# A change to a kernel

A Trainium2 kernel in Tile for eight cores. Each change is traced through the code before it is run; then its result is given, and at the end why.

## The inputs

From the reference program:

~~~python
kernel_name = 'mk_seq_preln_d1_jaxref_r4_1d669d'
~~~

The reference program's inputs, by name, type and shape, before any split over the cores:

~~~text
L0_attn_x: bfloat16 [8, 1024, 256]
L0_attn_ln_g: bfloat16 [256]
L0_attn_ln_b: bfloat16 [256]
L0_attn_W_in: bfloat16 [256, 1024]
L0_attn_conv_w: bfloat16 [512, 1, 4]
L0_attn_conv_b: bfloat16 [512]
L0_attn_W_xproj: bfloat16 [512, 96]
L0_attn_W_dt: bfloat16 [64, 512]
L0_attn_b_dt: bfloat16 [512]
L0_attn_A_log: bfloat16 [512, 16]
L0_attn_D_param: bfloat16 [512]
L0_attn_W_out: bfloat16 [512, 256]
L0_ffn_Wg: bfloat16 [256, 8]
L0_ffn_bg: bfloat16 [8]
L0_ffn_W1: bfloat16 [8, 256, 512]
L0_ffn_b1: bfloat16 [8, 512]
L0_ffn_W2: bfloat16 [8, 512, 256]
L0_ffn_b2: bfloat16 [8, 256]
L0_ffn_gamma: bfloat16 [256]
L0_ffn_beta: bfloat16 [256]
~~~

## The kernel

This version passes the check below.

~~~python
import contextlib
from concourse import mybir
from concourse.masks import make_identity
F = mybir.ActivationFunctionType
A = mybir.AluOpType
BF = mybir.dt.bfloat16
F32 = mybir.dt.float32
ET = mybir.EngineType
TCS = [256, 256, 256, 128, 128]
NCH = len(TCS)
OFF = [sum(TCS[:i]) for i in range(NCH)]
NTS = [t // 128 for t in TCS]
SPU = [512 // t for t in TCS]
UPK = [16 // k for k in SPU]
NUS = [4 * k for k in UPK]
QUICK = [False, False, True, True, True]
GU = [sum(NUS[:i]) for i in range(NCH + 1)]
NST = 16
SEQ = 1024
EPS = 1e-5
def input_shard_spec():
    return {"L0_attn_x": (("core_a", "core_b", "hbm"), None, None)}
def kernel(tc, ins, outs):
    nc = tc.nc
    V, S, P, T = nc.vector, nc.scalar, nc.gpsimd, nc.tensor
    out = outs[0]
    p = {k.replace("L0_", ""): v for k, v in ins.items()}
    x = p["attn_x"]
    events = []
    def at(t, f, *a):
        events.append((t, len(events), f, a))
    with contextlib.ExitStack() as es:
        cst = es.enter_context(tc.sbuf_pool(name="cst", bufs=1))
        sb = es.enter_context(tc.sbuf_pool(name="sb", bufs=2))
        ps = es.enter_context(tc.psum_pool(name="ps", bufs=1))
        def mm():
            return ps.tile([128, 512], F32, name="mm", tag="mm", bufs=3)
        xt = cst.tile([128, 8, 256], BF, name="xt")
        xv = x[0, :, :].rearrange("(b q) d -> q b d", q=128)
        Win = cst.tile([128, 2, 1024], BF, name="Win")
        winv = p["attn_W_in"][:, :].rearrange("(k q) n -> q k n", q=128)
        rows = cst.tile([16, 128], BF, name="rows")
        cwr = sb.tile([1, 2048], BF, name="cwr", tag="dg", bufs=4)
        nk = cst.tile([128, 512], BF, name="nk")
        V.memset(nk[:], -1.0 / 256)
        nc.sync.dma_start(out=xt[:, 0:2, :], in_=xv[:, 0:2, :])
        nc.scalar.dma_start(out=Win[:, :, 0:512], in_=winv[:, :, 0:512])
        nc.sync.dma_start(out=cwr[:], in_=p["attn_conv_w"][:, :, :].rearrange("a b c -> b (a c)"))
        r0 = 0
        rowidx = {}
        for nm, ap, eng in (("g", p["attn_ln_g"], nc.sync), ("b", p["attn_ln_b"], nc.sync), ("cb", p["attn_conv_b"], nc.scalar), ("bdt", p["attn_b_dt"], nc.sync), ("D", p["attn_D_param"], nc.sync)):
            k = ap.shape[0] // 128
            eng.dma_start(out=rows[r0:r0 + k, :], in_=ap[:].rearrange("(k q) -> k q", q=128))
            rowidx[nm] = r0
            r0 += k
        nc.scalar.dma_start(out=Win[:, :, 512:], in_=winv[:, :, 512:])
        Alog = cst.tile([128, 4, NST], BF, name="Alog")
        nc.gpsimd.dma_start(out=Alog[:], in_=p["attn_A_log"][:, :].rearrange("(k q) n -> q k n", q=128))
        Wxp = cst.tile([128, 4, 96], BF, name="Wxp")
        nc.sync.dma_start(out=Wxp[:], in_=p["attn_W_xproj"][:, :].rearrange("(k q) n -> q k n", q=128))
        Wdt = cst.tile([64, 512], BF, name="Wdt")
        nc.sync.dma_start(out=Wdt[:], in_=p["attn_W_dt"][:, :])
        nc.sync.dma_start(out=xt[:, 2:8, :], in_=xv[:, 2:8, :])
        I = cst.tile([128, 128], BF, name="I")
        I2 = cst.tile([128, 128, 2], BF, name="I2")
        ones = cst.tile([1, 128], BF, name="ones")
        mhalf = cst.tile([128, 16], F32, name="mhalf")
        zz = cst.tile([128, 8], F32, name="zz")
        sel = cst.tile([8, 8, 128], BF, name="sel")
        sel1 = cst.tile([8, 8, 128], BF, name="sel1")
        vec = cst.tile([128, 16], F32, name="vec")
        cws = sb.tile([128, 4, 512], BF, name="cws", tag="Cb", bufs=4)
        dD = cst.tile([128, 4, 128], BF, name="dD")
        Wc = [cst.tile([128, 2, 512], BF, name=f"Wc{k}") for k in range(4)]
        u = cst.tile([128, 4, SEQ], BF, name="u")
        z = cst.tile([128, 4, SEQ], BF, name="z")
        dl = cst.tile([128, 4, SEQ], BF, name="dl")
        hT = cst.tile([128, 2, 4 + SEQ], BF, name="hT")
        xr = cst.tile([128, 8, 256], BF, name="xr")
        h = cst.tile([128, 8, 256], BF, name="h")
        Bt = cst.tile([128, 8, 16], BF, name="Bt")
        Aneg = cst.tile([128, 4, NST], F32, name="Aneg")
        bs = cst.tile([128, 8, 6], F32, name="bs")
        mv = cst.tile([128, 8, 2], F32, name="mv")
        q = cst.tile([128, 2, 8], F32, name="q")
        qk = cst.tile([128, 4, 8], F32, name="qk")
        cdram = nc.dram_tensor("cdram", [NST, SEQ], BF)
        st = [dict() for _ in range(NCH)]
        W = {}
        def col(nm, i):
            return vec[:, rowidx[nm] + i:rowidx[nm] + i + 1]
        def consts0():
            V.memset(mhalf[:], -0.5)
            V.memset(zz[:], 0.0)
            V.memset(ones[:], 1.0)
            V.memset(hT[:, :, 0:4], 0.0)
            make_identity(nc, I[:])
        at(-5.0, consts0)
        def warm(n):
            pt = ps.tile([128, 512], F32, name="acc", tag="acc", bufs=1)
            for i in range(n):
                T.matmul(pt[:], lhsT=nk[:, 0:128], rhs=nk[:], start=True, stop=True)
        def vecs():
            pr = mm()
            T.matmul(pr[:, 0:16], lhsT=rows[:, :], rhs=I[:16, :16], start=True, stop=True)
            V.tensor_copy(vec[:], pr[:, 0:16])
        def cwp(k):
            pt = mm()
            T.matmul(pt[:], lhsT=ones[:], rhs=cwr[:].rearrange("o (c k) -> o k c", k=4)[:, k, :], start=True, stop=True)
            S.activation(cws[:, k, :], pt[:], F.Copy)
        def wcmul(i):
            k, kt = i // 2, i % 2
            (P if i in (3, 5) else V).tensor_tensor(Wc[k][:, kt, :], Win[:, kt, 0:512], cws[:, k, :], A.mult)
        def late_loads(after):
            def ld(name, shape, src):
                t = cst.tile(shape, BF, name=name)
                i = nc.sync.dma_start(out=t[:], in_=src)
                tc.add_manual_dep(i.ins, after.ins.name, mybir.DependencyInfo(mybir.DependencyClass.Sync, mybir.DependencyReason.DATA), reason="late load")
                W[name] = t
            ld("b1", [8, 512], p["ffn_b1"][:, :])
            ld("Wout", [128, 4, 256], p["attn_W_out"][:, :].rearrange("(k q) n -> q k n", q=128))
            ld("Wg", [128, 2, 8], p["ffn_Wg"][:, :].rearrange("(k q) n -> q k n", q=128))
            ld("b2", [8, 256], p["ffn_b2"][:, :])
            ld("gam", [128, 256], p["ffn_gamma"][:].rearrange("(a d) -> a d", a=1).broadcast_to([128, 256]))
            ld("bet", [128, 256], p["ffn_beta"][:].rearrange("(a d) -> a d", a=1).broadcast_to([128, 256]))
            ld("bg", [1, 8], p["ffn_bg"][:].rearrange("(a d) -> a d", a=1))
            ld("W1", [128, 8, 2, 512], p["ffn_W1"][:, :, :].rearrange("e (k q) f -> q e k f", q=128))
            ld("W2", [128, 8, 4, 256], p["ffn_W2"][:, :, :].rearrange("e (k q) f -> q e k f", q=128))
        def lateconst():
            V.tensor_copy(I2[:], I[:].rearrange("q (t o) -> q t o", o=1).broadcast_to([128, 128, 2]))
            P.tensor_scalar(sel[:], I[0:8, 0:8].rearrange("q (e o) -> q e o", o=1).broadcast_to([8, 8, 128]), 1.0 / 256, None, A.mult)
            P.tensor_copy(sel1[:], I[0:8, 0:8].rearrange("q (e o) -> q e o", o=1).broadcast_to([8, 8, 128]))
            for k in range(4):
                P.tensor_scalar(dD[:, k, :], I[:], col("D", k), None, A.mult)
        def w1fold(e):
            pt = mm()
            T.matmul(pt[:], lhsT=nk[:, 0:128], rhs=W["W1"][:, e, 0, :], start=True, stop=False)
            T.matmul(pt[:], lhsT=nk[:, 0:128], rhs=W["W1"][:, e, 1, :], start=False, stop=False)
            T.matmul(pt[:], lhsT=sel[:, e, :], rhs=W["b1"][:, :], start=False, stop=True)
            vb = sb.tile([128, 512], BF, name="vb", bufs=2)
            S.activation(vb[:], pt[:], F.Copy)
            return vb
        def w1fold2(e, cell):
            nc.gpsimd.dma_start(out=W["W1"][:, e, :, :], in_=cell[e][:].rearrange("q (o f) -> q o f", o=1).broadcast_to([128, 2, 512]), accum_op=A.add)
        def pstat(lo, hi):
            for b in range(lo, hi):
                V.bn_stats(bs[:, b, :], xt[:, b, :])
            for b in range(lo, hi):
                V.bn_aggr(mv[:, b, :], bs[:, b, :])
            V.tensor_scalar(q[:, 0, lo:hi], mv[:, lo:hi, 1], 1.0 + EPS, EPS * EPS, A.mult, A.add)
            P.tensor_tensor(q[:, 0, lo:hi], q[:, 0, lo:hi], mhalf[:, :hi - lo], A.pow)
        def pq1(lo, hi):
            V.tensor_scalar(q[:, 1, lo:hi], mv[:, lo:hi, 1], EPS, None, A.add)
            P.tensor_tensor(q[:, 1, lo:hi], q[:, 1, lo:hi], mhalf[:, :hi - lo], A.pow)
        def ph(lo, hi):
            V.scalar_tensor_tensor(qk[:, 0, lo:hi], mv[:, lo:hi, 0], -1.0, q[:, 0, lo:hi], A.mult, A.mult)
            for b in range(lo, hi):
                i = V.tensor_scalar(h[:, b, :], xt[:, b, :], q[:, 0, b:b + 1], qk[:, 0, b:b + 1], A.mult, A.add)
            return i
        def pxr(lo, hi):
            V.tensor_scalar(qk[:, 1, lo:hi], q[:, 1, lo:hi], 1.0, None, A.add)
            V.scalar_tensor_tensor(qk[:, 2, lo:hi], mv[:, lo:hi, 0], -1.0, q[:, 1, lo:hi], A.mult, A.mult)
            for b in range(lo, hi):
                V.tensor_scalar(xr[:, b, :], xt[:, b, :], qk[:, 1, b:b + 1], qk[:, 2, b:b + 1], A.mult, A.add)
        def phT(c, cell):
            pt = mm()
            for k in range(2):
                for b in range(2):
                    T.matmul(pt[:, k * 256 + b * 128:k * 256 + (b + 1) * 128], lhsT=h[:, 2 * c + b, k * 128:(k + 1) * 128], rhs=I[:], start=True, stop=True)
            cell["hT", c] = pt
        def phT2(c, cell):
            for k in range(2):
                V.tensor_scalar(hT[:, k, 4 + c * 256:260 + c * 256], cell["hT", c][:, k * 256:(k + 1) * 256], col("g", k), col("b", k), A.mult, A.add)
        def pu(c, kp, cell):
            pt = mm()
            t0 = c * 256
            for kk in range(2):
                k = 2 * kp + kk
                i = 0
                for tap in range(4):
                    for kt in range(2):
                        T.matmul(pt[:, kk * 256:(kk + 1) * 256], lhsT=Wc[tap][:, kt, k * 128:(k + 1) * 128], rhs=hT[:, kt, 1 + tap + t0:257 + tap + t0], start=i == 0, stop=i == 7)
                        i += 1
            cell["u", c, kp] = pt
        def pu2(c, kp, cell, func):
            for kk in range(2):
                k = 2 * kp + kk
                S.activation(u[:, k, c * 256:(c + 1) * 256], cell["u", c, kp][:, kk * 256:(kk + 1) * 256], func, bias=col("cb", k))
        def pz(c, kp, cell):
            pt = mm()
            for kk in range(2):
                k = 2 * kp + kk
                for kt in range(2):
                    T.matmul(pt[:, kk * 256:(kk + 1) * 256], lhsT=Win[:, kt, 512 + k * 128:512 + (k + 1) * 128], rhs=hT[:, kt, 4 + c * 256:260 + c * 256], start=kt == 0, stop=kt == 1)
            cell["z", c, kp] = pt
        def pz2(c, kp, cell, func):
            S.activation(z[:, 2 * kp:2 * kp + 2, c * 256:(c + 1) * 256], cell["z", c, kp][:].rearrange("q (k t) -> q k t", k=2), func)
        def pdbc(c, cell):
            ts = slice(c * 256, (c + 1) * 256)
            pt = mm()
            for k in range(4):
                T.matmul(pt[:96, :256], lhsT=Wxp[:, k, :], rhs=u[:, k, ts], start=k == 0, stop=k == 3)
            pb = mm()
            for b in range(2):
                for k in range(4):
                    T.matmul(pb[:, b * 16:(b + 1) * 16], lhsT=u[:, k, c * 256 + b * 128:c * 256 + (b + 1) * 128], rhs=Wxp[:, k, 64:80], start=k == 0, stop=k == 3)
            cell["dbc", c], cell["pB", c] = pt, pb
        def pdbc2(c, cell):
            ts = slice(c * 256, (c + 1) * 256)
            dbc = sb.tile([96, 256], BF, name="dbc")
            V.tensor_copy(dbc[:], cell["dbc", c][:96, :256])
            V.tensor_copy(Bt[:, 2 * c:2 * c + 2, :], cell["pB", c][:, :32].rearrange("q (b n) -> q b n", n=16))
            cell["dbcs", c] = dbc
            nc.sync.dma_start(out=cdram[:, ts], in_=dbc[80:96, :])
        def pdt(c, kp, cell):
            pt = mm()
            for kk in range(2):
                k = 2 * kp + kk
                T.matmul(pt[:, kk * 256:(kk + 1) * 256], lhsT=Wdt[:, k * 128:(k + 1) * 128], rhs=cell["dbcs", c][0:64, :], start=True, stop=True)
            cell["dt", c, kp] = pt
        def pdt2(c, kp, cell, func):
            for kk in range(2):
                k = 2 * kp + kk
                S.activation(dl[:, k, c * 256:(c + 1) * 256], cell["dt", c, kp][:, kk * 256:(kk + 1) * 256], func, bias=col("bdt", k))
        def aneg():
            S.activation(Aneg[:], Alog[:], F.Exp)
        def aneg2():
            V.tensor_scalar(Aneg[:], Aneg[:], -1.0, None, A.mult)
        def q0(c):
            d = st[c]
            o, n = OFF[c], TCS[c]
            d["du"] = sb.tile([128, 4, 256], BF, name="du", bufs=1)
            d["duT"] = sb.tile([128, 2, 512], BF, name="duT")
            V.tensor_tensor(d["du"][:, :, :n], dl[:, :, o:o + n], u[:, :, o:o + n], A.mult)
        def qT(c, b):
            d = st[c]
            pt = mm()
            for k in range(4):
                T.matmul(pt[:, k * 128:(k + 1) * 128], lhsT=d["du"][:, k, b * 128:(b + 1) * 128], rhs=I[:], start=True, stop=True)
            d["pT", b] = pt
        def qT2(c, b):
            if c == 0 and b == 0:
                V.tensor_copy(st[c]["duT"][:, b, :], st[c]["pT", b][:])
            else:
                S.activation(st[c]["duT"][:, b, :], st[c]["pT", b][:], F.Copy)
        def qg(c, b, lo=0, hi=8):
            if lo == 0:
                st[c].setdefault("dg", {})[b] = sb.tile([128, 8, 128, 2], BF, name="dg", tag="dg", bufs=4)
            V.tensor_tensor(
                st[c]["dg"][b][:, lo:hi], I2[:].rearrange("q t (o l) -> q o t l", o=1).broadcast_to([128, hi - lo, 128, 2]),
                Bt[:, OFF[c] // 128 + b, 2 * lo:2 * hi].rearrange("q (h o l) -> q h o l", o=1, l=2).broadcast_to([128, hi - lo, 128, 2]), A.mult)
        def qa0(c):
            a0 = sb.tile([128, 4, NST], F32, name="a0")
            V.tensor_tensor(a0[:], Aneg[:], dl[:, :, OFF[c]:OFF[c] + 1].broadcast_to([128, 4, NST]), A.mult)
            st[c]["a0"] = a0
        def qa1(c):
            S.activation(st[c]["a0"][:], st[c]["a0"][:], F.Exp)
        def qC(c):
            n = TCS[c]
            w = 2048 // n
            st[c]["Cb"] = []
            for j in range(16 // w):
                t = sb.tile([128, 2048], BF, name="Cb", tag="Cb", bufs=4)
                nc.sync.dma_start(out=t[:].rearrange("q (n t) -> q n t", t=n), in_=cdram[w * j:w * j + w, OFF[c]:OFF[c] + n].rearrange("(a n) t -> a n t", a=1).broadcast_to([128, w, n]))
                st[c]["Cb"].append(t)
        NR = 12
        def un(c, i):
            return i // UPK[c], SPU[c] * (i % UPK[c])
        def sbegin(c):
            d = st[c]
            d["carry"] = sb.tile([128, 4, NST], BF, name="carry")
            d["yz"] = sb.tile([128, 4, 256], BF, name="yz")
            if c == 0:
                pairs = [cst.tile([128, 1024], BF, name=f"rg{i}") for i in range(NR // 2)]
                W["ring"] = [pairs[i // 2][:, i % 2 * 512:i % 2 * 512 + 512] for i in range(NR)]
                for t in pairs:
                    V.memset(t[:].rearrange("q (n t) -> q n t", n=4)[:, :, 0:1], 0.0)
                fl = [xt[:].rearrange("q b d -> q (b d)")[:, i * 1024:(i + 1) * 1024] for i in range(2)]
                fl += [w[:].rearrange("q k c -> q (k c)") for w in Wc] + [Win[:, i, :] for i in range(2)] + [hT[:, i, 0:1024] for i in range(2)]
                W["a34"] = fl + [t[:] for t in pairs]
        def sexp(c, i):
            k, n0 = un(c, i)
            n = TCS[c]
            if c == 3:
                a = W["a34"][i]
                for j in range(4):
                    S.activation(a.rearrange("q (h s t) -> q h s t", h=2, t=128)[:, :, j, 1:], dl[:, k, OFF[c]:OFF[c] + 256].rearrange("q (h t) -> q h t", t=128)[:, :, 1:], F.Exp, scale=Aneg[:, k, n0 + j:n0 + j + 1])
                S.activation(a.rearrange("q (s t) -> q s t", t=128)[:, :, 0:1], zz[:].rearrange("q (n o) -> q n o", o=1), F.Copy)
                return
            a = W["ring"][(GU[c] + i) % NR].rearrange("q (n t) -> q n t", t=n)
            for j in range(SPU[c]):
                S.activation(a[:, j, 1:], dl[:, k, OFF[c] + 1:OFF[c] + n], F.Exp, scale=Aneg[:, k, n0 + j:n0 + j + 1])
        def scorr(c, k):
            st[c]["corr", k] = sb.tile([128, NST], BF, name="corr")
            P.tensor_tensor(st[c]["corr", k][:], st[c]["a0"][:, k, :], st[c - 1]["carry"][:, k, :], A.mult)
        def sm(c, i):
            d = st[c]
            k, n0 = un(c, i)
            m = ps.tile([128, 512], F32, name="m", tag="m", bufs=3)
            ops = []
            for j in range(SPU[c]):
                for b in range(NTS[c]):
                    n = n0 + j
                    ops.append((j * TCS[c] + b * 128, 128, d["duT"][:, b, k * 128:(k + 1) * 128], d["dg"][b][:, n // 2, :, n % 2]))
                if c > 0:
                    ops.append((j * TCS[c], 1, I[:], d["corr", k][:, n0 + j:n0 + j + 1]))
            for jj, (o, wd, lt, rh) in enumerate(ops):
                T.matmul(m[:, o:o + wd], lhsT=lt, rhs=rh, start=jj == 0, stop=jj == len(ops) - 1, skip_group_check=True)
            d["m", i] = m
        def sscan(c, i):
            d = st[c]
            if i % 4 == 0:
                d["s", i // 4] = sb.tile([128, 4, 512], BF, name="s", bufs=3)
            if c < 3:
                V.tensor_tensor_scan(d["s", i // 4][:, i % 4, :], W["ring"][(GU[c] + i) % NR], d["m", i][:], 0.0, A.mult, A.add)
            else:
                V.tensor_tensor_scan(d["s", i // 4][:, i % 4, :], W["a34"][i][:, (c - 3) * 512:(c - 2) * 512], d["m", i][:], 0.0, A.mult, A.add)
        def sr(c, i):
            d = st[c]
            k, n0 = un(c, i)
            n = TCS[c]
            r = sb.tile([128, 512], BF, name="r", bufs=6)
            eng = V if (i % 8 == 5 and c == 0) or (c == NCH - 1 and i in (11, 13, 15)) else P
            o = n0 * n % 2048
            eng.tensor_tensor(r[:], d["s", i // 4][:, i % 4, :], d["Cb"][n0 * n // 2048][:, o:o + 512], A.mult)
            d["r", i] = r
            if i % 4 == 3 and c + 1 < NCH:
                lo = SPU[c] * (i // 4 * 4 % UPK[c])
                P.tensor_copy(d["carry"][:, k, lo:lo + 4 * SPU[c]], d["s", i // 4][:].rearrange("q a (n t) -> q (a n) t", t=n)[:, :, n - 1])
        def sy(c, i):
            d = st[c]
            k, n0 = un(c, i)
            n, g = TCS[c], SPU[c]
            if i % 16 == 0:
                d["y"] = ps.tile([128, 512], F32, name="y", tag="y", bufs=1)
                for e in range(g):
                    T.matmul(d["y"][:, e * n:(e + 1) * n], lhsT=dD[:, k + e, :], rhs=u[:, k + e, OFF[c]:OFF[c] + n], start=e == 0, stop=False, skip_group_check=True)
            for j in range(g):
                T.matmul(d["y"][:, (k % g) * n:(k % g + 1) * n], lhsT=I[:], rhs=d["r", i][:, j * n:(j + 1) * n], start=False, stop=i % 16 == 15 and j == g - 1, skip_group_check=True)
        def syz(c, kp):
            d = st[c]
            n, g = TCS[c], SPU[c]
            V.tensor_tensor(d["yz"][:, g * kp:g * kp + g, :n], d["y"][:].rearrange("q (k t) -> q k t", k=g), z[:, g * kp:g * kp + g, OFF[c]:OFF[c] + n], A.mult)
        def ln_stats(c, src):
            d = st[c]
            NT, n = NTS[c], TCS[c]
            b_ = sb.tile([128, 2, 6], F32, name="bst2")
            m_ = sb.tile([128, 2, 2], F32, name="mv2")
            d["lq"] = sb.tile([128, 2, 2], F32, name="lq")
            d["lm"] = m_
            for b in range(NT):
                V.bn_stats(b_[:, b, :], src(b))
            for b in range(NT):
                V.bn_aggr(m_[:, b, :], b_[:, b, :])
            V.tensor_scalar(d["lq"][:, 0, :NT], m_[:, :NT, 1], EPS, None, A.add)
            P.tensor_tensor(d["lq"][:, 0, :NT], d["lq"][:, 0, :NT], mhalf[:, :NT], A.pow)
        def ln_nb(c):
            d = st[c]
            NT, n = NTS[c], TCS[c]
            V.scalar_tensor_tensor(d["lq"][:, 1, :NT], d["lm"][:, :NT, 0], -1.0, d["lq"][:, 0, :NT], A.mult, A.mult)
        def m1(c):
            d = st[c]
            NT, n = NTS[c], TCS[c]
            pt = mm()
            for b in range(NT):
                o = pt[:, b * 256:(b + 1) * 256]
                for k in range(4):
                    T.matmul(o, lhsT=d["yz"][:, k, b * 128:(b + 1) * 128], rhs=W["Wout"][:, k, :], start=k == 0, stop=False)
                T.matmul(o, lhsT=I[:], rhs=xr[:, OFF[c] // 128 + b, :], start=False, stop=True)
            d["p1"] = pt
        def m1b(c):
            d = st[c]
            NT, n = NTS[c], TCS[c]
            d["x2"] = sb.tile([128, 2, 256], F32, name="x2", bufs=1)
            S.activation(d["x2"][:].rearrange("q b d -> q (b d)")[:, :NT * 256], d["p1"][:, :NT * 256], F.Copy)
        def m2(c):
            d = st[c]
            NT, n = NTS[c], TCS[c]
            d["xf"] = sb.tile([128, 2, 256], BF, name="xf")
            d["x2b"] = sb.tile([128, 2, 256], BF, name="x2b")
            for b in range(NT):
                if c < NCH - 1:
                    S.activation(d["xf"][:, b, :], d["x2"][:, b, :], F.Identity, scale=d["lq"][:, 0, b:b + 1], bias=d["lq"][:, 1, b:b + 1])
                else:
                    V.tensor_scalar(d["xf"][:, b, :], d["x2"][:, b, :], d["lq"][:, 0, b:b + 1], d["lq"][:, 1, b:b + 1], A.mult, A.add)
            P.tensor_tensor(d["x2b"][:, :NT], d["x2"][:, :NT], W["bet"][:].rearrange("q (o d) -> q o d", o=1).broadcast_to([128, NT, 256]), A.add)
        def m3(c):
            d = st[c]
            NT, n = NTS[c], TCS[c]
            pt = mm()
            for k in range(2):
                for b in range(NT):
                    T.matmul(pt[:, k * n + b * 128:k * n + (b + 1) * 128], lhsT=d["xf"][:, b, k * 128:(k + 1) * 128], rhs=I[:], start=True, stop=True)
            d["p3"] = pt
        def m3b(c):
            d = st[c]
            NT, n = NTS[c], TCS[c]
            d["xfT"] = sb.tile([128, 2, 256], BF, name="xfT")[:, :, :n]
            d["xfp"] = sb.tile([128, 2, 256], BF, name="xfp")[:, :, :n]
            if c < NCH - 1:
                S.activation(d["xfT"], d["p3"][:, :2 * n].rearrange("q (k t) -> q k t", k=2), F.Copy)
            else:
                V.tensor_copy(d["xfT"], d["p3"][:, :2 * n].rearrange("q (k t) -> q k t", k=2))
            S.activation(d["xfp"], d["p3"][:, :2 * n].rearrange("q (k t) -> q k t", k=2), F.Copy, bias=1.0)
        def m4(c):
            d = st[c]
            NT, n = NTS[c], TCS[c]
            pt = mm()
            for b in range(NT):
                for k in range(2):
                    T.matmul(pt[:, b * 8:b * 8 + 8], lhsT=d["xfT"][:, k, b * 128:(b + 1) * 128], rhs=W["Wg"][:, k, :], start=k == 0, stop=False)
                T.matmul(pt[:, b * 8:b * 8 + 8], lhsT=ones[:], rhs=W["bg"][:], start=False, stop=True)
            d["p4"] = pt
        def m4b(c):
            d = st[c]
            NT, n = NTS[c], TCS[c]
            nt = NT
            lg = sb.tile([128, 2, 8], F32, name="lg")[:, :nt]
            top = sb.tile([128, 2, 8], F32, name="top")[:, :nt]
            d["lg"], d["top"] = lg, top
            d["ex"] = sb.tile([128, 2, 8], F32, name="ex")[:, :nt]
            V.tensor_copy(lg, d["p4"][:, :nt * 8].rearrange("q (b e) -> q b e", e=8))
            for b in range(nt):
                V.max(top[:, b, :], lg[:, b, :])
            V.tensor_tensor(d["ex"], lg, top[:, :, 0:1].broadcast_to([128, nt, 8]), A.subtract)
        def m4e(c):
            d = st[c]
            S.activation(d["ex"], d["ex"], F.Exp)
        def m4c(c):
            d = st[c]
            NT, n = NTS[c], TCS[c]
            nt = NT
            w = sb.tile([128, 2, 8], F32, name="w")[:, :nt]
            sm_ = sb.tile([128, 2, 1], F32, name="sm")[:, :nt]
            d["wb"] = sb.tile([128, 2, 8], BF, name="wb")[:, :nt]
            V.tensor_tensor(w, d["lg"], d["top"][:, :, 1:2].broadcast_to([128, nt, 8]), A.is_ge)
            V.tensor_tensor(w, w, d["ex"], A.mult)
            V.reduce_sum(sm_, w, axis=mybir.AxisListType.X)
            V.reciprocal(sm_, sm_[:])
            V.tensor_tensor(d["wb"], w, sm_.broadcast_to([128, nt, 8]), A.mult)
        def m5(c):
            d = st[c]
            NT, n = NTS[c], TCS[c]
            pw = mm()
            for b in range(NT):
                T.matmul(pw[:8, b * 128:(b + 1) * 128], lhsT=d["wb"][:, b, :], rhs=I[:], start=True, stop=True)
            d["pw"] = pw
        def m5b(c):
            d = st[c]
            NT, n = NTS[c], TCS[c]
            d["wT"] = sb.tile([8, 256], BF, name="wT")[:, :n]
            V.tensor_copy(d["wT"], d["pw"][:8, :n])
            if not QUICK[c]:
                dr = nc.dram_tensor(f"wdram{c}", [8, n], BF)
                nc.sync.dma_start(out=dr[:, :], in_=d["wT"])
                d["wB"] = sb.tile([128, 8, 256], BF, name="wB", bufs=1)[:, :, :n]
                nc.sync.dma_start(out=d["wB"], in_=dr[:, :].rearrange("(o e) t -> o e t", o=1).broadcast_to([128, 8, n]))
        def m6(c):
            d = st[c]
            NT, n = NTS[c], TCS[c]
            tag = "acc" if c < NCH - 1 else "y"
            d["acc"] = ps.tile([128, 512], F32, name=tag, tag=tag, bufs=1)
            for b in range(NT):
                o = d["acc"][:, b * 256:(b + 1) * 256]
                T.matmul(o, lhsT=d["wT"][:, b * 128:(b + 1) * 128], rhs=W["b2"][:], start=b == 0, stop=False, skip_group_check=True)
                T.matmul(o, lhsT=I[:], rhs=d["xf"][:, b, :], start=False, stop=False, skip_group_check=True)
        def wsel(c, e):
            n, g = TCS[c], SPU[c]
            pt = mm()
            for j in range(g):
                T.matmul(pt[:, j * n:(j + 1) * n], lhsT=sel1[:, e + j, :], rhs=st[c]["wT"], start=True, stop=True)
                st[c]["ws", e + j] = pt[:, j * n:(j + 1) * n]
        def mxe(c, e):
            d = st[c]
            n = TCS[c]
            xe = sb.tile([128, 2, 256], BF, name="xe", bufs=3)
            src = d["ws", e] if QUICK[c] else d["wB"][:, e, :]
            V.tensor_tensor(xe[:, :, :n], d["xfp"], src.rearrange("q (a t) -> q a t", a=1).broadcast_to([128, 2, n]), A.mult)
            d["xe", e] = xe
        def mw1(c, e, fp):
            d = st[c]
            n, g = TCS[c], SPU[c]
            pt = mm() if c < NCH - 1 or e % 2 else ps.tile([128, 512], F32, name="m", tag="m", bufs=3)
            for ff in range(g):
                fi = g * fp + ff
                for kt in range(2):
                    T.matmul(pt[:, ff * n:(ff + 1) * n], lhsT=W["W1"][:, e, kt, fi * 128:(fi + 1) * 128], rhs=d["xe", e][:, kt, :n], start=kt == 0, stop=kt == 1)
            d["ph", e, fp] = pt
        def mrelu(c, e, fp):
            d = st[c]
            hh = sb.tile([128, 512], BF, name="hh", bufs=4)
            if (c == NCH - 1 and e % 2):
                V.tensor_scalar(hh[:], d["ph", e, fp][:], 0.0, None, A.max)
            else:
                S.activation(hh[:], d["ph", e, fp][:], F.Relu)
            d["hh", e, fp] = hh
        def mw2(c, e, fp):
            d = st[c]
            n, g = TCS[c], SPU[c]
            last = e == 7 and fp == 4 // g - 1
            for b in range(NTS[c]):
                for ff in range(g):
                    T.matmul(d["acc"][:, b * 256:(b + 1) * 256], lhsT=d["hh", e, fp][:, ff * n + b * 128:ff * n + (b + 1) * 128], rhs=W["W2"][:, e, g * fp + ff, :], start=False, stop=last and b == NTS[c] - 1 and ff == g - 1, skip_group_check=True)
        def m9(c):
            d = st[c]
            NT, n = NTS[c], TCS[c]
            o = sb.tile([128, 2, 256], BF, name="o")
            d["o"] = o
            for b in range(NT):
                if c < NCH - 1:
                    S.activation(o[:, b, :], d["acc"][:, b * 256:(b + 1) * 256], F.Identity, scale=d["lq"][:, 0, b:b + 1], bias=d["lq"][:, 1, b:b + 1])
                else:
                    V.tensor_scalar(o[:, b, :], d["acc"][:, b * 256:(b + 1) * 256], d["lq"][:, 0, b:b + 1], d["lq"][:, 1, b:b + 1], A.mult, A.add)
        def m10(c):
            d = st[c]
            NT, n = NTS[c], TCS[c]
            o = d["o"]
            E = P if c < NCH - 1 else V
            E.tensor_tensor(o[:, :NT], o[:, :NT], W["gam"][:].rearrange("q (o d) -> q o d", o=1).broadcast_to([128, NT, 256]), A.mult)
            E.tensor_tensor(o[:, :NT], o[:, :NT], d["x2b"][:, :NT], A.add)
        def gather(c):
            d = st[c]
            NT, n = NTS[c], TCS[c]
            ev = sb.tile([128, 4096], BF, name="ev", bufs=1)[:, :8 * NT * 256].rearrange("q (r f) -> q r f", r=8)
            with tc.collective(replica_groups=[list(range(8))], shared_outs=[ev], sems=1) as cc:
                (recv,) = cc.sems
                cc.remote_dma_broadcast_einops(ev, d["o"][:].rearrange("q b d -> q (b d)")[:, :NT * 256], remote_sem=recv, repeat="R p f -> S p R f")
                cc.wait_inc(recv, 16, acquire=[ev])
            for b in range(NT):
                for hf in range(2 if c == NCH - 1 else 1):
                    w = 8 if c < NCH - 1 else 4
                    (nc.scalar if hf else nc.sync).dma_start(
                        out=out[hf * w:hf * w + w, OFF[c] + b * 128:OFF[c] + (b + 1) * 128, :].rearrange("r q d -> q r d"), in_=ev[:, hf * w:hf * w + w, b * 256:(b + 1) * 256])
        cell = {}
        at(-4.9, warm, 8)
        for k in range(4):
            at(-4.8 + .01 * k, cwp, k)
        at(-4.7, aneg)
        at(-4.6, pstat, 0, 2)
        def phf():
            late_loads(ph(0, 2))
        at(-4.5, phf)
        at(-4.4, vecs)
        at(-4.3, phT, 0, cell)
        at(-4.25, warm, 7)
        at(-3.84, aneg2)
        for i in range(8):
            at(-4.2 + 0.01 * i + (.2 if i > 3 else 0), wcmul, i)
        at(-4.1, phT2, 0, cell)
        at(-3.85, lateconst)
        for kp in range(2):
            at(-3.8 + .2 * kp, pu, 0, kp, cell)
            at(-3.7 + .2 * kp, pu2, 0, kp, cell, F.Silu)
        at(-3.2, pdbc, 0, cell)
        at(-3.15, pdbc2, 0, cell)
        for kp in range(2):
            at(-3.1 + .1 * kp, pdt, 0, kp, cell)
            at(-3.05 + .1 * kp, pdt2, 0, kp, cell, F.Softplus)
        at(-2.9, qC, 0)
        at(-2.8, qg, 0, 0, 0, 8)
        at(-2.8, qg, 0, 1, 0, 3)
        at(-2.7, q0, 0)
        at(0.05, qg, 0, 1, 3, 8)
        for b in range(2):
            at(-2.2 + .02 * b, qT, 0, b)
            at(-2.15 + .02 * b, qT2, 0, b)
        at(-2.1, sbegin, 0)
        U = 1.5
        TT = [U * GU[c] for c in range(NCH + 1)]
        L = U * 32
        for c in range(NCH):
            T0 = TT[c]
            if c > 0:
                at(T0 - 16 * U, sbegin, c)
                for k in range(4):
                    at(T0 + U * (UPK[c] * k - 3.2), scorr, c, k)
            for i in range(NUS[c]):
                t = T0 + U * i
                if c < 4:
                    at(max(t - U * (NR - 1.6), -2.0) if c < 3 else T0 + U * (1.3 * i - 12), sexp, c, i)
                at(max(t - U * 2, -1.9), sm, c, i)
                at(t, sscan, c, i)
                at(t + 0.3, sr, c, i)
                lag = U * (3.2 if c < NCH - 1 else max(1.8, 3.3 - .15 * i))
                at(t + lag + (1.7 if i == 16 else 0.21 if i == 17 else 0), sy, c, i)
                if i % 16 == 15:
                    at(t + lag + (2.4 if i == 15 and c < 3 else 1.4), syz, c, i // 16)
        def timeP(c, t):
            at(t, phT, c, cell)
            at(t + 1.2, phT2, c, cell)
            for kp in range(2):
                at(t + 2.6 + 2.4 * kp, pu, c, kp, cell)
                at(t + 8.0 + .01 * kp, pu2, c, kp, cell, F.Silu)
                at(t + 7.2 + 1.4 * kp, pz, c, kp, cell)
                at(t + 8.8 + .2 * kp, pz2, c, kp, cell, F.Silu)
            at(t + 12.3, pdbc, c, cell)
            at(t + 14.5, pdbc2, c, cell)
            for kp in range(2):
                at(t + 15.7 + .5 * kp, pdt, c, kp, cell)
                at(t + 17.5 + .01 * kp, pdt2, c, kp, cell, F.Softplus)
        def timeQ(c, tC):
            at(tC, qC, c)
            T0 = TT[c]
            at(T0 - 12, q0, c)
            for b in range(NTS[c]):
                at(T0 - 10.5 + .3 * b, qT, c, b)
                at(T0 - 9 + .3 * b, qT2, c, b)
                at(T0 - 11 + 3.2 * b, qg, c, b)
            at(T0 - 10.0, qa0, c)
            at(T0 - 8.0, qa1, c)
        def z0():
            for kp in range(2):
                pz2(0, kp, cell, F.Silu)
        at(0.1, pstat, 2, 4)
        at(1.6, ph, 2, 4)
        timeP(1, 3.0)
        for kp in range(2):
            at(3.0 + 8.7 + .2 * kp, pz, 0, kp, cell)
            at(3.0 + 9.1 + .2 * kp, pz2, 0, kp, cell, F.Silu)
        at(12.1, pstat, 4, 8)
        at(14.0, ph, 4, 8)
        timeP(2, 24.0)
        timeQ(1, 20.0)
        timeQ(2, TT[1] + 10)
        timeQ(3, TT[2] + 20)
        timeQ(4, TT[3] + 2)
        at(30.0, pq1, 0, 8)
        for b in range(8):
            at(33.0 + U * b, (lambda b=b: pxr(b, b + 1)))
        timeP(3, 2 * L + 1.0)
        for e in range(8):
            t = 22 + 6.5 * e
            def wf(e=e):
                cell[e] = w1fold(e)
            at(t, wf)
            at(t + 2.0, w1fold2, e, cell)
        def timeM(c, t, dte, span):
            last = c == NCH - 1
            at(t, m1, c)
            if last:
                at(t + .5, lambda: ln_stats(c, lambda b: st[c]["p1"][:, b * 256:(b + 1) * 256]))
                hops = (.8, 1.8, 2.0, 2.5, 3.0, 3.4, 4.2, 4.5, 5.0, 5.5, 6.0, 6.5)
            else:
                at(t + 3.3, lambda: ln_stats(c, lambda b: st[c]["x2"][:, b, :]))
                hops = (1.3, 6.3, 7.2, 8.8, 10.0, 11.5, 13.7, 14.6, 17.0, 18.0, 20.0, dte - 1.9)
                if QUICK[c]:
                    hops = tuple(.8 * v for v in hops[:-1]) + hops[-1:]
            for dt, f in zip(hops, (m1b, ln_nb, m2, m3, m3b, m4, m4b, m4e, m4c, m5, m5b, m6)):
                at(t + dt, f, c)
            te = t + dte
            x, y = (1.2, 1.7) if last else (2.0, 2.4)
            nf = 4 // SPU[c]
            for e in range(8):
                s = te + span * e
                if QUICK[c] and e % SPU[c] == 0:
                    at(s - x - .2, wsel, c, e)
                at(s - x, mxe, c, e)
                for fp in range(nf):
                    at(s + fp * span / nf, mw1, c, e, fp)
                    at(s + fp * span / nf + .7, mrelu, c, e, fp)
                    at(s + fp * span / nf + y, mw2, c, e, fp)
            tf = te + 7 * span + (nf - 1) * span / nf + y + (.6 if last else 2.0)
            at(tf, lambda: ln_stats(c, lambda b: st[c]["acc"][:, b * 256:(b + 1) * 256]))
            at(tf + (.5 if last else 2.5), ln_nb, c)
            at(tf + (.6 if last else 3.2), m9, c)
            at(tf + (.7 if last else 5.0), m10, c)
            print("MoE", c, round(t, 1), round(te, 1), round(tf, 1), [round(v, 1) for v in TT])
            return tf + (1 if last else 7)
        for c in range(NCH):
            tM = TT[c + 1] - U + U * (3.2 if c < NCH - 1 else 1.8) + 1.4 + (.6 if c == NCH - 1 else 1.2)
            te = timeM(c, tM, [27.5, 27.5, 18.5, 19.1, 8.0][c], [3.7, 3.2, 2.0, 1.0, 1.1][c])
            at(te, gather, c)
        events.sort(key=lambda e: e[:2])
        with tc.manual_schedule(engines={ET.Activation, ET.DVE, ET.PE, ET.Pool}):
            for _, _, f, a in events:
                f(*a)
~~~

## The check

Each version is built for the chip and then run in the instruction-level simulator with its race detector on. The run must end, and the outputs must be finite and agree with the reference within bounds. A version can fail by a data race, a semaphore race, a deadlock, NaN or inf, wrong values, a read of memory that it has not written, or a refusal by the build. The simulator fills memory that was never written with NaN and refuses most reads of bytes that still belong to an earlier tile. Tile gives a tile its slot at its first write; tiles of one tag take their slots in the order in which the code first writes them, while other ready work may be reordered; a deadlock over slots is found when the kernel is built.

## Change 1, to the kernel above

~~~diff
--- before.py
+++ after.py
@@ -577,7 +577,7 @@
             for i in range(NUS[c]):
                 t = T0 + U * i
                 if c < 4:
-                    at(max(t - U * (NR - 1.6), -2.0) if c < 3 else T0 + U * (1.3 * i - 12), sexp, c, i)
+                    at(max(t - U * (NR - 1.6), -2.0) if c < 3 else T0 + U * (1.25 * i - 9), sexp, c, i)
                 at(max(t - U * 2, -1.9), sm, c, i)
                 at(t, sscan, c, i)
                 at(t + 0.3, sr, c, i)
@@ -627,7 +627,7 @@
         at(30.0, pq1, 0, 8)
         for b in range(8):
             at(33.0 + U * b, (lambda b=b: pxr(b, b + 1)))
-        timeP(3, 2 * L + 1.0)
+        timeP(3, L + 1.0)
         for e in range(8):
             t = 22 + 6.5 * e
             def wf(e=e):
~~~

### Trace

1. Diff, in order.
   - Hunk 1: the emission time of `sexp` for c == 3 goes from `T0 + U * (1.3 * i - 12)` to `T0 + U * (1.25 * i - 9)`. It touches `W["a34"]` (xt, Wc, Win, hT and the ring pairs), `dl`, `Aneg` and the Activation order.
   - Hunk 2: `timeP(3, 2 * L + 1.0)` becomes `timeP(3, L + 1.0)`. It moves phT, pu, pz, pdbc, pdt and their readers for c = 3, and so the order of tag "mm" (PSUM, bufs=3) and the writes of hT, u, z, dl, Bt and cdram.

2. Constants. NUS = [32, 32, 32, 16, 16], so GU = [0, 32, 64, 96, 112, 128]. With U = 1.5, TT = [0, 48, 96, 144, 168, 192] and L = 48.

3. Hunk 1: does each decay unit still precede its scan? `sexp(3, i)` is at 130.5 + 1.875i and `sscan(3, i)` at 144 + 1.5i. For i = 0 that is 130.5 against 144, for i = 8 it is 145.5 against 156, for i = 15 it is 158.6 against 166.5. For c = 4 the scans start at 168. The order holds throughout.

4. Hunk 1: are the aliased buffers free? `a34[10]` is ring pair 0, written at 149.25. The last c = 2 scan reading the ring is at 96 + 46.5 = 142.5. `a34[0..9]` overlay xt, Wc, Win and hT. The last reads are `pxr` at 43.5 and `pz(3, 1)` at 49 + 8.6 = 57.6, both before 130.5. These writes follow the reads in code order, so that worry ends here.

5. Hunk 2: are the inputs ready? `ph` for blocks 4 to 8 is at 14.0, so h[:, 6:8] exists before `phT(3)` at 49. hT columns 772 to 1027 are written by `phT2` at 50.2, before `pu` at 51.6. The three halo columns come from c = 2 at 25.2. Data order is sound.

6. Hunk 2: who else takes tag "mm" near 49 to 58? `def mm()` gives three slots.
   - `w1fold(e)` is at 22 + 6.5e: e = 4 at 48, e = 5 at 54.5, e = 6 at 61.
   - `timeM(0, ...)` starts at 48 - 1.5 + 4.8 + 1.4 + 1.2 = 53.9, giving `m1(0)` at 53.9 and `m1b(0)` at 55.2.
   - `timeP(3, 49)` gives phT 49.0, phT2 50.2, pu kp0 51.6, pu kp1 54.0, pu2 at 57.00 and 57.01, pz kp0 at 56.2.

7. Run the slots by hand. The e = 4 fold is read at once by its `S.activation(vb[:], pt[:], F.Copy)`. The phT tile is read by `phT2` at 50.2. Then:
   - 51.6: pu(3,0) takes a slot; its only reader is `pu2(3,0)` on Activation at 57.00.
   - 53.9: m1(0) takes a slot; its only reader is `m1b(0)` on Activation at 55.2, `S.activation(d["x2"]...`.
   - 54.0: pu(3,1) takes a slot; its only reader is `pu2(3,1)` on Activation at 57.01.
   - 54.5: w1fold(5) asks for a fourth tile.

8. Does the fourth request merely wait? Its first matmul needs one of the three tiles released. All three releases are Activation instructions, emitted at 55.2, 57.00 and 57.01. In the same event at 54.5, `w1fold` emits its own `S.activation(vb[:], pt[:], F.Copy)`, which is before all three. The block is `tc.manual_schedule(engines={ET.Activation, ET.DVE, ET.PE, ET.Pool})`, with events called in time order, so Activation keeps that order. The Trainium skill's PSUM page says the ScalarE queue is strict FIFO. Hence the vb copy waits for w1fold's matmuls, the matmuls wait for a slot, and every slot waits for an Activation instruction behind the vb copy. That is a closed cycle, whichever of the three slots is picked.

9. Did the earlier timing avoid this? With timeP(3) at 97, pu is at 99.6 and 102.0, and m1(1) at 101.9. The same three tiles are live, but the next request is pz at 104.2, after `m1b(1)` at 103.2. The last fold, e = 7, is at 67.5. For timeP(2, 24), the fold at 28.5 finds only pu(2,0) live. So those counts agree with a build that passes.

10. Remaining places. qT(1) at 37.5 and 37.8 briefly makes a fourth request over pdbc(2)'s two tiles, but its wait is on `pdbc2` on VectorE at 38.5, whose predecessors need only earlier work; no cycle there. Storage for u, z, dl and Bt is in full-length constants, so the earlier c = 3 writes overwrite nothing live.

11. Weighing. Hunk 1 is harmless by its times. Hunk 2 puts a fourth "mm" tile at 54.5 with all three holders freed only behind its own reader on Activation. The cycle is fixed by emission order, not by timing, and it should be found when slots are assigned in the build, before any value is computed. The forecast is a deadlock.

Verdict before the run: it deadlocks (chance of passing: 4 in 100).

### Result

The version deadlocked.

~~~text
concourse.bass_interp.DeadlockException: Deadlock detected!
Tile mm_1209 (needed by I-1210, InstMatmult from kernel.py::137) is waiting for a slot of tag 'mm' (without tag= or offset=, a tile's tag is its name) of pool 'ps' (bufs=3); all of that tag's slots are held by mm_1130, mm_1168, mm_1188.
If the tiles on a line above must be live at the same time, raise bufs= for their tag or give some of them another tag.
Core 0, ins I-1211, InstMatmult from kernel.py::138 deadlocked waiting for instruction I-1210, InstMatmult from kernel.py::137 to start in instruction I-1211
Core 0, ins I-1212, InstMatmult from kernel.py::139 deadlocked waiting for instruction I-1211, InstMatmult from kernel.py::138 to start in instruction I-1212
Core 0, ins I-1214, InstActivation from kernel.py::141 deadlocked waiting for instruction I-1212, InstMatmult from kernel.py::139 to complete in instruction I-1214
Core 0, ins I-1215, InstActivation from kernel.py::292 deadlocked waiting for instruction I-1214, InstActivation from kernel.py::141 to start in instruction I-1215
Core 0, ins I-1216, InstActivation from kernel.py::292 deadlocked waiting for instruction I-1215, InstActivation from kernel.py::292 to start in instruction I-1216
Core 0, ins I-1218, InstActivation from kernel.py::375 deadlocked waiting for instruction I-1216, InstActivation from kernel.py::292 to start in instruction I-1218
Core 0, ins I-1223, InstMatmult from kernel.py::308 deadlocked waiting for instruction I-1212, InstMatmult from kernel.py::139 to start in instruction I-1223
Core 0, ins I-1224, InstMatmult from kernel.py::308 deadlocked waiting for instruction I-1223, InstMatmult from kernel.py::308 to start in instruction I-1224
Core 0, ins I-1225, InstMatmult from kernel.py::308 deadlocked waiting for instruction I-1224, InstMatmult from kernel.py::308 to start in instruction I-1225
Core 0, ins I-1225, InstMatmult from kernel.py::308 deadlocked waiting for instruction I-1223, InstMatmu
~~~

## Trying a fix

Steps 7 and 8 found this: I-1210 to I-1212 are `w1fold(5)`'s matmuls, mm_1209 their tile, mm_1130, mm_1168 and mm_1188 the holders, I-1214 the `vb` copy, and I-1218 by its place `m1b(0)`. At most three tiles may be live; only `pu(3,1)` need follow that fold.

~~~diff
--- before.py
+++ after.py
@@ -628,5 +628,5 @@
         for b in range(8):
             at(33.0 + U * b, (lambda b=b: pxr(b, b + 1)))
-        timeP(3, L + 1.0)
+        timeP(3, L + 1.8)
         for e in range(8):
             t = 22 + 6.5 * e
~~~

`pu(3,1)` moves to 54.8, so the fold at 54.5 finds two live tiles, `pu(3,0)` and `m1(0)`. Later peaks stay at three: `pz` at 57.0, `m3(0)` at 62.7 beside the `pdbc` pair, and `m4(0)` with both `pdt` tiles at 66.0. The last fold, 67.5, follows both `pdt2` reads at 67.3 and 67.31. No storage is added, and the aliases keep their order. The main risk is a request missed in the count. Chance of passing: 93 in 100.

The patched version passed the check.

The run confirms that `w1fold(5)` gets its slot once `pu(3, 1)` comes after it; the patched version was not run on a chip. The patch cures the fault and adds no wait or storage. It gives up 0.8 of the 48 units by which hunk 2 moved `timeP(3)`. The margin is 0.3, 54.5 against 54.8. By the same count, moving that fold past `m1b(0)` at 55.2 and before `pz(3, 0)` at 56.2 should also mend it; that was not run. Neither hunk was run alone, so neither is proven singly.

## Why change 1 failed

The rule is that a tile request may wait for a slot only if the readers of some holder, on whatever engine, can all run without waiting, directly or through other instructions, for the requester's first write, its reader or anything queued behind either. It comes from `bufs=3` and the order that `manual_schedule` fixes. The old kernel was protected because `timeP(3)` stood at 97, after the last fold at 67.5.

The build stops while the instructions are being ordered, so no program exists and nothing reaches a chip.

The trace in hindsight. Steps 6 to 8 decided it and hold. Step 9 is false where it says of the old timing that the same three tiles are live and "the next request is pz at 104.2". It leaves out `mw1(0, e, fp)`, which also takes "mm" tiles, at 101.75 and 103.6. So `pu(3, 1)` at 102.0 and `pz(3, 0)` at 104.2 are each a fourth request in the kernel that passes. They only wait, because `mrelu` frees a tile at 102.45 and at 104.3, ahead of each requester's own reader on Activation. That hunk 1 is harmless is supported by the patched version, which keeps it beside the later `timeP(3)`; hunk 1 was not run by itself.

To carry over. When a block of work is moved in a fixed engine order, count the live tiles of its PSUM tag at every request there. Where a request finds all slots held, check that the readers of at least one holder can run without anything queued behind that request's first write or its own reader, on any engine.
